# A change to a kernel

A Trainium2 kernel in raw Bass. Each change is traced through the code before it is run; then its result is given, and at the end why.

## The inputs

The reference program's inputs, by name, type and shape:

~~~text
x: float32 [6250, 128]
src: int32 [200000]
dst: int32 [200000]
edge_weight: float32 [200000]
L0_gnn_weight: float32 [3, 128, 128]
L0_gnn_w_ih: float32 [384, 128]
L0_gnn_w_hh: float32 [384, 128]
L0_gnn_b_ih: float32 [384]
L0_gnn_b_hh: float32 [384]
L1_gnn_W0: float32 [128, 128]
L1_gnn_b0: float32 [128]
L1_gnn_W1: float32 [128, 128]
L1_gnn_b1: float32 [128]
L1_gnn_W2: float32 [128, 128]
L1_gnn_b2: float32 [128]
~~~

## The kernel

This version passes the check below. Parts that the changes do not touch are left out, as marked.

~~~python
from contextlib import ExitStack
import concourse.bass as bass
from concourse import mybir
F32 = mybir.dt.float32
I32 = mybir.dt.int32
F16 = mybir.dt.float16
BF16 = mybir.dt.bfloat16
ALU = mybir.AluOpType
ACT = mybir.ActivationFunctionType
P = 128
N_NODES = 6250
N_EDGES = 200000
N_LAYERS = 3
EPS = 1e-5
NORM_BOUND = 12.0
TINY = 2.0 ** -100
EXPONENT = 0x7F800000
MAGNITUDE = 0x7FFFFFFF
ONE_EXP = 1 << 23
BIAS = 127
HALF_TOP = 14
TILES = -(-N_NODES // P)
NODES = TILES * P
FULL = N_NODES // P
TAIL = N_NODES - FULL * P
GROUPS = 14
GW = NODES // GROUPS
SUB = GW // 4
PARTS = GW // SUB
STRIPS = NODES // SUB
SLABS = 7
SH = TILES // SLABS
ROW = TILES * SUB
SIZE = STRIPS * P * ROW
WIN = 2
SLOTS = P
SHARE = SLOTS // WIN
LANES = 112
GATHERS = NODES // WIN // LANES
WINDOWS = GATHERS * LANES
FOREIGN = P
PREPS = 4
PG = GATHERS // PREPS
BATCH = 8
BUFS = 4
WPARTS = 3
STRIP_BATCHES = SUB // WIN // BATCH
STRIPS_PER_GATHER = WIN * LANES // SUB
BATCHES_PER_GATHER = STRIPS_PER_GATHER * STRIP_BATCHES
EB = 125
BLOCKS = N_EDGES // EB
CHUNK = 4
CHUNKS = [(c, min(CHUNK, TILES - c)) for c in range(0, TILES, CHUNK)]
NC = len(CHUNKS)
def gnn_program(nc, x, src, dst, firsts, edge_weight, gnn_w, w_ih, w_hh, b_ih, b_hh,
                W0, b0, W1, b1, W2, b2, out):
    ctx = ExitStack()
    with ctx:
        def sb(name, shape, dt=F32):
            return ctx.enter_context(nc.sbuf_tensor(name, shape, dt))
        def sem(name):
            return ctx.enter_context(nc.semaphore(name))
        adj_w = nc.dram_tensor("adj_w", [SIZE + P], F32).ap()
        adj_c = nc.dram_tensor("adj_c", [SIZE + P], F32).ap()
        adj_h = nc.dram_tensor("adj_h", [SIZE], F16).ap()
        def strip_rows(adj):
            return adj[0:SIZE].rearrange("(u p e) -> u p e", p=P, e=ROW)
        def strips(adj):
            return adj[0:SIZE].rearrange("(u p h c) -> p u h c", p=P, h=TILES, c=SUB)
        xT = sb("xT", [P, NODES])
        shared = sb("shared", [P, NODES + 6 * GW])
        KINDS = 2 + WIN
        transposed = shared[:, 0:KINDS * LANES].rearrange("p (k w) -> p k w", k=KINDS)
        columns = shared[:, KINDS * LANES:KINDS * LANES + (2 + WPARTS * WIN) * LANES].bitcast(BF16)\
            .rearrange("p (b k w) -> p b k w", b=2, k=2 + WPARTS * WIN)
        resT = shared[:, 0:NODES]
        def gate_buffer(i):
            return shared[:, NODES + i * GW:NODES + (i + 1) * GW]
        Y = sb("Y", [P, TILES, P])
# ... lines 80 to 102 left out
        unscale = sb("unscale", [P, 1], I32)
        bases = sb("bases", [LANES, GATHERS])
        n_blocks = sb("n_blocks", [LANES, GATHERS])
        in_block = sb("in_block", [LANES, GATHERS])
        block_i = sb("block_i", [LANES, GATHERS], I32)
        starts = sb("starts", [LANES, GATHERS])
        starts_i = sb("starts_i", [LANES, GATHERS], I32)
        below = sb("below", [LANES, WIN + 1, GATHERS])
        places = sb("places", [LANES, WIN, GATHERS])
        degrees = sb("degrees", [LANES, WIN, GATHERS])
        take = sb("take", [LANES, WIN, GATHERS + 2])
        take_i = sb("take_i", [LANES, WIN, GATHERS + 2], I32)
        take_now = sb("take_now", [LANES, WIN], I32)
        slot_lo = sb("slot_lo", [LANES, WIN, GATHERS + 1])
        slot_hi = sb("slot_hi", [LANES, WIN, GATHERS + 1])
        disorder = sb("disorder", [LANES, PREPS])
        covered = sb("covered", [LANES, 2])
# ... lines 120 to 144 left out
        ps = ctx.enter_context(nc.psum_tensor("ps", [P, 8, 512], F32))
# ... lines 146 to 157 left out
        s_setv = sem("s_setv")
# ... lines 159 to 171 left out
        s_var = sem("s_var")
        s_std = sem("s_std")
        s_rec = sem("s_rec")
        s_spread = sem("s_spread")
        s_norm = sem("s_norm")
        s_res = sem("s_res")
        s_outp = sem("s_outp")
        s_outa = sem("s_outa")
        s_sc = sem("s_sc")
        s_bnd = sem("s_bnd")
        s_yh = sem("s_yh")
        s_mark = sem("s_mark")
        s_tops = sem("s_tops")
        s_out = sem("s_out")
        s_first = sem("s_first")
        s_pv = sem("s_pv")
        s_rows = [sem(f"s_rows{c}") for c in range(PREPS)]
        s_wdst = [sem(f"s_wdst{c}") for c in range(PREPS)]
        s_take = sem("s_take")
        s_wsrc = sem("s_wsrc")
        s_wwgt = sem("s_wwgt")
        s_key = sem("s_key")
        s_cov = sem("s_cov")
        s_flag = sem("s_flag")
        s_colp = sem("s_colp")
        s_cola = sem("s_cola")
        s_colv = sem("s_colv")
        s_hot = sem("s_hot")
        s_zero_hot = sem("s_zero_hot")
        s_hotw = sem("s_hotw")
        s_bmm = sem("s_bmm")
        s_bev = sem("s_bev")
        s_strip = [sem("s_strip0"), sem("s_strip1")]
        s_sfree = sem("s_sfree")
        s_built = sem("s_built")
        s_mark_dve = sem("s_mark_dve")
        s_mark_pool = sem("s_mark_pool")
        s_mark_pe = sem("s_mark_pe")
        GV = 5
        BV = 19
        N_IN = 17
        N_CONST = 20
        AHEAD = 2
        KEY_STEPS = 7
        COL_STEPS = 2 * WPARTS
        KEYS_AT = 2
        SOURCES_AT = 4
        TRANSPOSE_AT = 5
        WEIGHTS_AT = 10
        COLUMNS_AT = 12
        BLOCK_STEPS, START_STEPS, DEGREE_STEPS = PG + 2, 4, 9
        order = [("block", 0)]
        for c in range(1, PREPS):
            order += [("block", c), ("start", c - 1)] + ([("degree", c - 2)] if c > 1 else [])
        order += [("start", PREPS - 1), ("degree", PREPS - 2), ("degree", PREPS - 1)]
        BLOCKS_READY, STARTS_READY, steps = {}, {}, 1
        for kind, c in order:
            steps += {"block": BLOCK_STEPS, "start": START_STEPS, "degree": DEGREE_STEPS}[kind]
            if kind != "degree":
                (BLOCKS_READY if kind == "block" else STARTS_READY)[c] = steps
        PREP_ALL = steps + 9
        START = 1
        FREE = 2
        SC = 9
        SET0 = 1
        SET_ALL = SET0 + NC + 3 + 1
        ring_flat = ring[:, :, :, :, :].rearrange("p s u h c -> p (s u h c)")
        def prep(i, dt=F32, width=GATHERS * SLOTS):
            v = ring_flat[0:LANES, i * GATHERS * SLOTS:i * GATHERS * SLOTS + width]
            return v if dt == F32 else v.bitcast(dt)
        def by_window(v, width=SLOTS):
            return v.rearrange("p (g e) -> p g e", e=width)
        strip_w = ring_flat[:, 0:2 * ROW].rearrange("p (b h c) -> p b h c", b=2, h=TILES)
        strip_h = ring_flat[:, 2 * ROW:3 * ROW].bitcast(F16).rearrange("p (b h c) -> p b h c", b=2, h=TILES)
        y_flat = Y[:, :, :].rearrange("p t f -> p (t f)")
        def buffer_of(par, k):
            return (par * BATCHES_PER_GATHER + k) % BUFS
        def hots(start, width):
            return y_flat[:, start:start + BUFS * BATCH * width // 2].bitcast(BF16)\
                .rearrange("p (b x w) -> p b x w", b=BUFS, w=BATCH)
        hot_lo = hots(0, P)
        after_lo = BUFS * BATCH * P // 2
        hot_key = hots(after_lo, TILES)
        after_key = after_lo + BUFS * BATCH * TILES // 2
        hot_weight = ring_flat[:, 3 * ROW:3 * ROW + BUFS * BATCH * WPARTS * WIN * TILES // 2].bitcast(BF16)\
            .rearrange("p (b x w) -> p b x w", b=BUFS, w=BATCH)
        def weigh(engine, par, k, first, n):
            lanes, cols = slice(k * BATCH, (k + 1) * BATCH), slice(first * WIN, (first + n) * WIN)
            buf = buffer_of(par, k)
            key = hot_key[:, buf, :, :].rearrange("p (o x) w -> p o x w", o=1)
            weight = columns[:, par, 2 + cols.start:2 + cols.stop, lanes].rearrange("p c (o w) -> p c o w", o=1)
            out = hot_weight[:, buf, cols.start * TILES:cols.stop * TILES, :].rearrange("p (c x) w -> p c x w", x=TILES)
            return engine.tensor_tensor(out, key.to_broadcast([P, n * WIN, TILES, BATCH]),
                                        weight.to_broadcast([P, n * WIN, TILES, BATCH]), ALU.mult)
        def stage(i, dt=F32):
            v = y_flat[0:LANES, after_key + i * SLOTS:after_key + (i + 1) * SLOTS]
            return v if dt == F32 else v.bitcast(dt)
        src_now, key_now, lo_now, int_now, from_lo, to_hi = range(6)
        weights_now = (6, 7)
        COLUMN_BANK = 4 * ((TRANSPOSE_AT + 1) % 2)
        ring_h = ring_flat[:, 0:SLABS * GW * SH // 2].bitcast(F16).rearrange(
# ... lines 273 to 276 left out
        def group(t, g):
            return t[:, bass.ds(g * GW, GW)]
        def tile_cols(t, n=1):
            return slice(t * P, (t + n) * P)
        block = ctx.enter_context(nc.Block())
        @block.sync
        def _(sp):
# ... lines 284 to 295 left out
            with sp.If(fits):
                with sp.Fori(0, GATHERS) as t:
                    for b in range(STRIPS_PER_GATHER):
                        u = STRIPS_PER_GATHER * t + b
# ... lines 300 to 304 left out
                        sp.wait_ge(s_strip[b], 32 * (t + 1))
                        sp.sem_inc(s_sfree, 1)
            with sp.Else():
                sp.wait_ge(s_zfill, 1)
# ... lines 309 to 312 left out
                with sp.Fori(0, BLOCKS) as b:
# ... lines 314 to 316 left out
                    for k, (t, a) in enumerate(cols):
                        sp.dma_start(t[:, :], a[edges].rearrange("(p o) -> p o", o=1)).then_inc(s_ld[k], 16)
                    for k, (t, a) in enumerate(((src_r, src), (dst_r, dst), (w_r, edge_weight))):
                        sp.dma_start(t[:, :], a[edges].rearrange("(o e) -> o e", o=1).to_broadcast([EB, EB]))\
                          .then_inc(s_ld[2 + k], 16)
                sp.wait_ge(s_scattered, START + BLOCKS)
            sp.sem_inc(s_built, 1)
            def stream(adj, dest, first):
                with sp.Fori(0, N_LAYERS) as l:
                    with sp.Fori(0, GROUPS) as g:
                        n = (first + l) * GROUPS + g
                        for s in range(SLABS):
                            sp.wait_ge(s_used, SLABS * n + s + 1)
                            sp.dma_start(dest[:, s, :, :, :],
                                         strips(adj)[:, bass.ds(PARTS * g, PARTS), s * SH:(s + 1) * SH, :])\
                              .then_inc(s_slab[s], 16)
# ... lines 333 to 346 left out
        def _(pool):
# ... lines 348 to 363 left out
            pool.memset(x_tops[:, :], NORM_BOUND).then_inc(s_const, 1)
            pool.iota(bases[:, :], pattern=[[WIN * LANES, GATHERS]], base=0, channel_multiplier=WIN,
                      allow_small_or_imprecise_dtypes=True).then_inc(s_const, 1)
            pool.iota(iota_lo[:, :, :], pattern=[[1, P], [0, BATCH]], base=0, channel_multiplier=0,
                      allow_small_or_imprecise_dtypes=True).then_inc(s_const, 1)
            pool.iota(iota_key[:, :, :], pattern=[[1, TILES], [0, BATCH]], base=-FOREIGN, channel_multiplier=0,
                      allow_small_or_imprecise_dtypes=True).then_inc(s_const, 1)
            pool.iota(slot_iota[:, :], pattern=[[1, SHARE]], base=0, channel_multiplier=0,
                      allow_small_or_imprecise_dtypes=True).then_inc(s_const, 1)
            pool.memset(ones[:, :], 1.0).then_inc(s_const, 1)
            pool.memset(take[:, :, :], 0.0).then_inc(s_const, 1)
            pool.memset(slot_lo[:, :, :], 0.0).then_inc(s_const, 1)
            pool.memset(slot_hi[:, :, :], 0.0).then_inc(s_const, 1)
            rows = by_window(prep(3, I32, GATHERS * EB), EB)
            def gather_blocks(c):
                pool.wait_ge(s_pv, BLOCKS_READY[c])
                for g in range(c * PG, (c + 1) * PG):
                    pool.indirect_dma_start(out=rows[:, g, :], out_offset=None, in_=dst.rearrange("(b e) -> b e", e=EB),
                                            in_offset=bass.IndirectOffsetOnAxis(ap=block_i[:, g:g + 1], axis=0))\
                        .then_inc(s_rows[c], 16)
            def gather_destinations(c):
                pool.wait_ge(s_pv, STARTS_READY[c])
                for g in range(c * PG, (c + 1) * PG):
                    pool.indirect_dma_start(out=by_window(prep(1, I32))[:, g, :], out_offset=None,
                                            in_=dst.rearrange("(e o) -> e o", o=1),
                                            in_offset=bass.IndirectOffsetOnAxis(ap=starts_i[:, g:g + 1], axis=0))\
                        .then_inc(s_wdst[c], 16)
            gather_blocks(0)
            for c in range(1, PREPS):
                gather_blocks(c)
                gather_destinations(c - 1)
            gather_destinations(PREPS - 1)
            pool.wait_ge(s_flag, 1)
            fits = pool.value_load(flag[0:1, 0:1], min_val=0, max_val=1)
            with pool.If(fits):
                def gather(arr, dt, to, s):
                    for d in range(WIN):
                        pool.indirect_dma_start(out=stage(to[d], dt)[:, d * SHARE:(d + 1) * SHARE], out_offset=None,
                                                in_=arr.rearrange("(e o) -> e o", o=1),
                                                in_offset=bass.IndirectOffsetOnAxis(ap=take_now[:, d:d + 1], axis=0))\
                            .then_inc(s, 16)
                def gather_sources(t):
                    pool.tensor_copy(take_now[:, :].rearrange("p (d o) -> p d o", o=1), take_i[:, :, bass.ds(t, 1)])\
                        .then_inc(s_take, 1)
                    pool.wait_ge(s_take, t + 1)
                    pool.sem_inc(s_mark_pool, 1)
                    gather(src, I32, (src_now, src_now), s_wsrc)
                pool.wait_ge(s_pv, PREP_ALL)
                pool.wait_ge(s_setp, NC)
                pool.memset(stage(weights_now[0]), 0.0).then_inc(s_zero_hot, 1)
                pool.memset(stage(weights_now[1]), 0.0).then_inc(s_zero_hot, 1)
                pool.wait_ge(s_zero_hot, 2)
                gather_sources(0)
                gather(edge_weight, F32, weights_now, s_wwgt)
                pool.wait_ge(s_key, KEY_STEPS)
                pool.wait_ge(s_colp, 1)
                pool.wait_ge(s_wwgt, 16 * WIN)
                gather_sources(1)
                gather(edge_weight, F32, weights_now, s_wwgt)
                with pool.Fori(0, GATHERS // 2) as i:
                    for par in range(2):
                        t = 2 * i + par
                        pool.wait_ge(s_colv, COL_STEPS * (t + 1))
                        for k in range(BATCHES_PER_GATHER):
                            if k == SOURCES_AT:
                                pool.wait_ge(s_key, KEY_STEPS * (t + 2))
                                pool.wait_ge(s_wwgt, 16 * WIN * (t + 2))
                                pool.sem_inc(s_mark_pool, 1)
                                gather_sources(t + 2)
                            if k == WEIGHTS_AT:
                                pool.wait_ge(s_colp, t + 2)
                                pool.sem_inc(s_mark_pool, 1)
                                gather(edge_weight, F32, weights_now, s_wwgt)
            with pool.Else():
                pool.wait_ge(s_zero, 16 * 2 * STRIPS)
                with pool.Fori(0, BLOCKS) as b:
                    pool.wait_ge(s_bv, START + BV * (b + 1))
                    pool.sem_inc(s_mark_pool, 1)
                    for adj, val, s in ((adj_w, w_sum, s_scw), (adj_c, count, s_scc)):
                        pool.indirect_dma_start(out=adj.rearrange("(e o) -> e o", o=1),
                                                out_offset=bass.IndirectOffsetOnAxis(ap=cell[:, 0:1], axis=0),
                                                in_=val[:, :], in_offset=None, compute_op=ALU.add).then_inc(s, 16)
                    pool.wait_ge(s_scw, 16 * (b + 1))
                    pool.wait_ge(s_scc, 16 * (b + 1))
                    pool.sem_inc(s_scattered, 1)
        @block.tensor
        def _(pe):
            pe.sem_inc(s_used, SLABS)
            pe.sem_inc(s_evac, FREE)
            pe.sem_inc(s_gate, FREE)
            for s in (s_gv, s_rz, s_n, s_ye, s_bv, s_scattered):
                pe.sem_inc(s, START)
            pe.sem_inc(s_bmm, BUFS)
            pe.sem_inc(s_bev, 2 * 2)
            pe.sem_inc(s_sfree, AHEAD)
            pe.sem_inc(s_cent, AHEAD)
            pe.wait_ge(s_const, N_CONST)
            pe.wait_ge(s_in, 16 * N_IN)
            for j, (c, n) in enumerate(CHUNKS):
                if j >= 2:
                    pe.wait_ge(s_setv, SET0 + j - 1)
                for k in range(n):
                    mm = pe.transpose(ps[:, 6 + j % 2, k * P:(k + 1) * P], Y[:, c + k, :], ident[:, :])
                mm.then_inc(s_setp, 1)
            for j in range(9):
                mm = pe.transpose(ps[:, j // 4, (j % 4) * P:(j % 4 + 1) * P], w_raw[:, j, :], ident[:, :])
            mm.then_inc(s_setp, 1)
            def node_major(layer, w):
                for j, (c, n) in enumerate(CHUNKS):
                    pe.wait_ge(s_ye, START + NC * layer + max(j - 1, 0))
                    for k in range(n):
                        mm = pe.matmul(ps[:, 6 + j % 2, k * P:(k + 1) * P], xT[:, tile_cols(c + k)], w,
                                       start=True, stop=True)
                    mm.then_inc(s_yp, 1)
                pe.wait_ge(s_ye, START + NC * layer + NC)
                pe.sem_inc(s_mark_pe, 1)
            def aggregate(n, bank, last=True):
                pe.wait_ge(s_evac, n + 1)
                for s in range(SLABS):
                    pe.wait_ge(s_slab[s], 16 * (n + 1))
                    for k in range(SH):
                        h = s * SH + k
                        mm = pe.matmul(ps[:, bank, 0:GW], Y[:, h, :], ring[:, s, :, k, :],
                                       start=(h == 0), stop=(last and h == TILES - 1))
                    mm.then_inc(s_used, 1)
            def gates(n, par, g):
                xg = xT[:, bass.ds(g * GW, GW)]
                pe.wait_ge(s_evac, FREE + n + 1)
                pe.wait_ge(s_rz, START + 2 * n)
                pe.wait_ge(s_gv, START + GV * n)
                for bank, c in ((2, 0), (3, 1)):
                    pe.matmul(ps[:, bank, 0:GW], wT[:, c, :], aggS[par], start=True, stop=False)
                    pe.matmul(ps[:, bank, 0:GW], wT[:, 3 + c, :], xg, start=False, stop=True)
                pe.matmul(ps[:, 4, 0:GW], wT[:, 2, :], aggS[par], start=True, stop=True)
                pe.matmul(ps[:, 5, 0:GW], wT[:, 5, :], xg, start=True, stop=True).then_inc(s_gate, 1)
# ... lines 499 to 505 left out
            with pe.If(fits):
                def slots_to_partitions(t, bank):
                    pe.wait_ge(s_key, KEY_STEPS * (t + 1))
                    pe.wait_ge(s_wwgt, 16 * WIN * (t + 1))
                    for kind, v in enumerate((key_now, lo_now) + weights_now):
                        mm = pe.transpose(ps[:, bank, kind * LANES:(kind + 1) * LANES], stage(v), ident[0:LANES, 0:LANES])
                    mm.then_inc(s_colp, 1)
                slots_to_partitions(0, COLUMN_BANK)
                pe.wait_ge(s_cola, 1)
                with pe.Fori(0, GATHERS // 2) as i:
                    for par in range(2):
                        t = 2 * i + par
                        for k in range(BATCHES_PER_GATHER):
                            n = BATCHES_PER_GATHER * t + k
                            bank, buf = 4 * (k % 2), buffer_of(par, k)
                            pe.wait_ge(s_bev, 2 * (n + 1))
# ... lines 522 to 524 left out
                            if k == TRANSPOSE_AT + 1:
                                pe.wait_ge(s_cola, t + 2)
                            pe.wait_ge(s_hot, 3 * n + 3)
                            for w in range(BATCH):
# ... lines 529 to 532 left out
                            for w in range(BATCH):
                                sums = ps[:, bank + WIN + w // 4, w % 4 * WIN * TILES:(w % 4 + 1) * WIN * TILES]
                                for part in range(WPARTS):
                                    cols = slice(part * WIN * TILES, (part + 1) * WIN * TILES)
                                    mm = pe.matmul(sums, hot_lo[:, buf, :, w], hot_weight[:, buf, cols, w],
                                                   start=(part == 0), stop=(part == WPARTS - 1))
                            mm.then_inc(s_bmm, 1)
            pe.wait_ge(s_built, 1)
# ... lines 541 to 577 left out
            with pe.If(fits):
                with pe.Fori(0, N_LAYERS) as l:
# ... lines 580 to 593 left out
                    pe.wait_ge(s_ye, START + NC * layer + NC)
                    pe.sem_inc(s_mark_pe, 1)
                    with pe.Fori(0, GROUPS // 2) as i:
                        for par in range(2):
                            n = n0 + 2 * i + par
                            pe.wait_ge(s_evac, n + 1)
                            for s in range(SLABS):
                                pe.wait_ge(s_slab[s], 16 * (n + 1))
                                for k in range(SH):
                                    for part in (Y_high, Y_low):
                                        mm = pe.matmul(ps[:, par, 0:GW], part[:, s * SH + k, :], ring_h[:, s, :, k, :],
                                                       start=(s == 0 and k == 0 and part is Y_high), stop=False)
                                mm.then_inc(s_used, 1)
                            pe.matmul(ps[:, par, 0:GW], wcur[:, :], group(xT, 2 * i + par),
# ... lines 608 to 630 left out
        def _(act):
# ... lines 632 to 645 left out
            def evac(n, par):
                act.wait_ge(s_used, SLABS * (n + 2))
                act.wait_ge(s_gate, n + 1)
                act.activation(aggS[par], ps[:, par, 0:GW], ACT.Copy).then_inc(s_evac, 1)
            def update(n):
                act.wait_ge(s_gate, FREE + n + 1)
                act.wait_ge(s_gv, START + GV * n)
                act.activation(r_t, ps[:, 2, 0:GW], ACT.Sigmoid, bias=brz[:, 0:1]).then_inc(s_rz, 1)
                act.activation(z_t, ps[:, 3, 0:GW], ACT.Sigmoid, bias=brz[:, 1:2]).then_inc(s_rz, 1)
                act.wait_ge(s_gv, START + GV * n + 2)
                act.activation(n_t, t_t, ACT.Tanh).then_inc(s_n, 1)
            act.wait_ge(s_flag, 1)
            fits = act.value_load(flag[0:1, 0:1], min_val=0, max_val=1)
            with act.If(fits):
                def take_columns(t):
                    act.wait_ge(s_colp, t + 1)
                    act.activation(transposed,
                                   ps[:, COLUMN_BANK, 0:KINDS * LANES].rearrange("p (k w) -> p k w", k=KINDS), ACT.Copy)\
                       .then_inc(s_cola, 1)
                take_columns(0)
                with act.Fori(0, GATHERS // 2) as i:
                    for par in range(2):
                        t = 2 * i + par
                        for k in range(BATCHES_PER_GATHER):
                            if k == TRANSPOSE_AT:
                                act.wait_ge(s_colv, COL_STEPS * (t + 1))
                                take_columns(t + 1)
                            n = BATCHES_PER_GATHER * t + k
                            b, part = divmod(k, STRIP_BATCHES)
                            if part == 0:
                                act.wait_ge(s_sfree, STRIPS_PER_GATHER * t + b + 1)
                            act.wait_ge(s_bmm, BUFS + n + 1)
                            bank = 4 * (k % 2)
                            cols = slice(part * BATCH * WIN, (part + 1) * BATCH * WIN)
                            act.activation(strip_h[:, b, :, cols].rearrange("p h (w d) -> p d w h", d=WIN),
                                           ps[:, bank:bank + 2, 0:BATCH * TILES].rearrange("p d (w h) -> p d w h", h=TILES),
# ... lines 682 to 699 left out
            def layer_norm(which):
                with act.Fori(0, GROUPS) as g:
                    act.wait_ge(s_cent, AHEAD + which * GROUPS + g + 1)
                    act.activation(group(y_flat, g), group(xT, g), ACT.Square).then_inc(s_sq, 1)
                act.wait_ge(s_var, which + 1)
                act.activation(y_flat[:, 0:GW], ps[:, 2, 0:GW], ACT.Sqrt, bias=eps_t[:, 0:1]).then_inc(s_std, 1)
# ... lines 706 to 738 left out
        def _(dve):
            dve.memset(Y[:, FULL, :], 0.0).then_inc(s_setv, 1)
            dve.wait_ge(s_const, N_CONST)
            prepared = [0]
            def prep_step(ins):
                prepared[0] += 1
                ins.then_inc(s_pv, 1)
                dve.wait_ge(s_pv, prepared[0])
            dve.wait_ge(s_first, 16)
            firsts_f = prep(5, F32, BLOCKS)
            prep_step(dve.tensor_copy(firsts_f, prep(4, I32, BLOCKS)))
            rows = by_window(prep(3, I32, GATHERS * EB), EB)
            def base_of(part, width):
                return bases[:, part].rearrange("p (g o) -> p g o", o=1).to_broadcast([LANES, PG, width])
            def prepare_block(c, part):
                for g in range(c * PG, (c + 1) * PG):
                    prep_step(dve.tensor_scalar(prep(0, F32, BLOCKS), firsts_f, bases[:, g:g + 1], 0.0, ALU.is_lt,
                                                ALU.add, accum_out=n_blocks[:, g:g + 1]))
                prep_step(dve.tensor_scalar(n_blocks[:, part], n_blocks[:, part], -1.0, 0.0, ALU.add, ALU.max))
                prep_step(dve.tensor_copy(block_i[:, part], n_blocks[:, part]))
            def prepare_start(c, part):
                dve.wait_ge(s_rows[c], 16 * PG)
                less = by_window(prep(4, F32, PG * EB), EB)
                prep_step(dve.tensor_tensor(less, rows[:, part, :], base_of(part, EB), ALU.is_lt))
                prep_step(dve.tensor_reduce(in_block[:, part], less, mybir.AxisListType.X, ALU.add))
                prep_step(dve.scalar_tensor_tensor(out=starts[:, part], in0=n_blocks[:, part], scalar=float(EB),
                                                   in1=in_block[:, part], op0=ALU.mult, op1=ALU.add))
                prep_step(dve.tensor_scalar(starts_i[:, part], starts[:, part], float(N_EDGES - SLOTS), None, ALU.min))
            def prepare_degree(c, part):
                dve.wait_ge(s_wdst[c], 16 * PG)
                rel, less = by_window(prep(2, F32, PG * SLOTS)), by_window(prep(4, F32, PG * SLOTS))
                prep_step(dve.tensor_tensor(rel, by_window(prep(1, I32))[:, part, :], base_of(part, SLOTS),
                                            ALU.subtract))
                for d in range(WIN + 1):
                    prep_step(dve.tensor_scalar(less, rel, float(d), None, ALU.is_lt))
                    prep_step(dve.tensor_reduce(below[:, d, part], less, mybir.AxisListType.X, ALU.add))
                falls = less[:, :, 0:SLOTS - 1]
                prep_step(dve.tensor_tensor(falls, rel[:, :, 0:SLOTS - 1], rel[:, :, 1:SLOTS], ALU.is_gt))
                prep_step(dve.tensor_scalar(falls, falls, 1.0, 0.0, ALU.mult, ALU.add, accum_out=disorder[:, c:c + 1]))
            for kind, c in order:
                part = slice(c * PG, (c + 1) * PG)
                {"block": prepare_block, "start": prepare_start, "degree": prepare_degree}[kind](c, part)
            real = slice(0, GATHERS)
            prep_step(dve.tensor_scalar(starts[:, :], starts[:, :], float(N_EDGES - SLOTS), None, ALU.min))
            prep_step(dve.tensor_tensor(places[:, :, :], below[:, 0:WIN, :],
                                        starts[:, :].rearrange("p (o g) -> p o g", o=1)
                                        .to_broadcast([LANES, WIN, GATHERS]), ALU.add))
            prep_step(dve.tensor_tensor(degrees[:, :, :], below[:, 1:WIN + 1, :], below[:, 0:WIN, :], ALU.subtract))
            prep_step(dve.tensor_scalar(take[:, :, real], places[:, :, :], float(N_EDGES - SHARE), None, ALU.min))
            prep_step(dve.tensor_copy(take_i[:, :, :], take[:, :, :]))
            prep_step(dve.tensor_tensor(slot_lo[:, :, real], places[:, :, :], take[:, :, real], ALU.subtract))
            prep_step(dve.tensor_tensor(slot_hi[:, :, real], slot_lo[:, :, real], degrees[:, :, :], ALU.add))
            prep_step(dve.tensor_scalar(degrees[:, :, :], degrees[:, :, :], float(SHARE), 0.0, ALU.min, ALU.add,
                                        accum_out=covered[:, 0:1]))
            prep_step(dve.tensor_scalar(disorder[:, :], disorder[:, :], float(-1), 0.0, ALU.mult, ALU.add,
                                        accum_out=covered[:, 1:2]))
            assert prepared[0] == PREP_ALL
            dve.wait_ge(s_cov, 1)
            dve.tensor_scalar(flag[:, :], ps[0:1, 4, 0:1], float(N_EDGES), None, ALU.is_equal).then_inc(s_flag, 1)
            dve.wait_ge(s_flag, 1)
            dve.wait_ge(s_setp, NC + 1)
            dve.tensor_tensor(brz[:, :], bih[:, 0:2], bhh[:, 0:2], ALU.add).then_inc(s_setv, 1)
            fits = dve.value_load(flag[0:1, 0:1], min_val=0, max_val=1)
            with dve.If(fits):
                def by_share(v):
                    return v.rearrange("p (d e) -> p d e", e=SHARE)
                def make_keys(t):
                    made = [0]
                    def key_step(ins):
                        made[0] += 1
                        ins.then_inc(s_key, 1)
                        dve.wait_ge(s_key, KEY_STEPS * t + made[0])
                    def edge_of(bounds):
                        return bounds[:, :, bass.ds(t, 1)].to_broadcast([LANES, WIN, SHARE])
                    slot = slot_iota[:, :].rearrange("p (o e) -> p o e", o=1).to_broadcast([LANES, WIN, SHARE])
                    key_step(dve.tensor_tensor(by_share(stage(from_lo)), slot, edge_of(slot_lo), ALU.is_ge))
                    key_step(dve.tensor_tensor(by_share(stage(to_hi)), slot, edge_of(slot_hi), ALU.is_lt))
                    key_step(dve.tensor_tensor(stage(to_hi), stage(to_hi), stage(from_lo), ALU.mult))
                    dve.wait_ge(s_wsrc, 16 * WIN * (t + 1))
                    key_step(dve.tensor_scalar(stage(int_now, I32), stage(src_now, I32), 7, None,
                                               ALU.logical_shift_right))
                    key_step(dve.scalar_tensor_tensor(out=stage(key_now), in0=stage(to_hi), scalar=float(-FOREIGN),
                                                      in1=stage(int_now, I32), op0=ALU.mult, op1=ALU.add))
                    key_step(dve.tensor_scalar(stage(int_now, I32), stage(src_now, I32), P - 1, None, ALU.bitwise_and))
                    key_step(dve.tensor_copy(stage(lo_now), stage(int_now, I32)))
                    assert made[0] == KEY_STEPS
                def make_columns(t, par):
                    made = [0]
                    def col_step(ins):
                        made[0] += 1
                        ins.then_inc(s_colv, 1)
                        dve.wait_ge(s_colv, COL_STEPS * t + made[0])
                    dve.wait_ge(s_cola, t + 1)
                    rest = transposed[:, 2:KINDS, :]
                    col_step(dve.tensor_copy(columns[:, par, 0:2, :], transposed[:, 0:2, :]))
                    for p in range(WPARTS):
                        part = columns[:, par, 2 + p * WIN:2 + (p + 1) * WIN, :]
                        col_step(dve.tensor_copy(part, rest))
                        if p < WPARTS - 1:
                            col_step(dve.tensor_tensor(rest, rest, part, ALU.subtract))
                    assert made[0] == COL_STEPS
                make_keys(0)
                make_columns(0, 0)
                with dve.Fori(0, GATHERS // 2) as i:
                    for par in range(2):
                        t = 2 * i + par
                        for k in range(BATCHES_PER_GATHER):
                            if k == KEYS_AT:
                                dve.wait_ge(s_colp, t + 1)
                                make_keys(t + 1)
                            if k == COLUMNS_AT:
                                make_columns(t + 1, 1 - par)
                            n = BATCHES_PER_GATHER * t + k
                            dve.wait_ge(s_bmm, n + 1)
                            for hot, iota, kind in ((hot_key, iota_key, 0), (hot_lo, iota_lo, 1)):
                                values = columns[:, par, kind, k * BATCH:(k + 1) * BATCH]\
                                    .rearrange("p (o w) -> p o w", o=1).to_broadcast(list(iota.shape))
                                dve.tensor_tensor(hot[:, buffer_of(par, k), :, :], iota[:, :, :], values, ALU.is_equal)\
                                   .then_inc(s_hot, 1)
                            dve.wait_ge(s_hot, 3 * n + 1)
                            weigh(dve, par, k, 0, WPARTS).then_inc(s_hot, 1)
                dve.wait_ge(s_wsrc, 16 * WIN * (GATHERS + 2))
                dve.wait_ge(s_wwgt, 16 * WIN * (GATHERS + 2))
            with dve.Else():
                dve.memset(ring_flat[:, 0:ROW], 0.0).then_inc(s_zfill, 1)
                with dve.Fori(0, BLOCKS) as b:
                    for s in s_ld:
                        dve.wait_ge(s, 16 * (b + 1))
                    dve.wait_ge(s_scattered, START + b)
                    done = [0]
                    def step(ins):
                        done[0] += 1
                        ins.then_inc(s_bv, 1)
                        if done[0] < BV:
                            dve.wait_ge(s_bv, START + BV * b + done[0])
                    strip, major, minor, col, rep, keep, m1, m2 = (scal[:, i:i + 1] for i in range(8))
                    step(dve.tensor_scalar(same[:, :], src_r[:, :], src_c[:, 0:1], None, ALU.is_equal))
                    step(dve.scalar_tensor_tensor(out=both[:, :], in0=dst_r[:, :], scalar=dst_c[:, 0:1], in1=same[:, :],
                                                  op0=ALU.is_equal, op1=ALU.mult))
                    for other, acc in ((w_r, w_sum), (both, count), (earlier, n_before)):
                        step(dve.tensor_tensor_reduce(junk[:, :], both[:, :], other[:, :], 1.0, 0.0, ALU.mult, ALU.add,
                                                      acc[:, :]))
                    step(dve.tensor_scalar(lo_i[:, :], src_c[:, :], P - 1, None, ALU.bitwise_and))
                    step(dve.tensor_scalar(hi_i[:, :], src_c[:, :], 7, None, ALU.logical_shift_right))
                    step(dve.tensor_scalar(m1, dst_c[:, :], 1.0, None, ALU.mult))
                    step(dve.tensor_scalar(tjunk[:, :], thresholds[:, :], m1, 0.0, ALU.is_le, ALU.add,
                                           accum_out=strip))
                    step(dve.scalar_tensor_tensor(out=major, in0=strip, scalar=float(P), in1=lo_i[:, :],
                                                  op0=ALU.mult, op1=ALU.add))
                    step(dve.scalar_tensor_tensor(out=col, in0=strip, scalar=float(-SUB), in1=dst_c[:, :],
                                                  op0=ALU.mult, op1=ALU.add))
                    step(dve.scalar_tensor_tensor(out=minor, in0=hi_i[:, :], scalar=float(SUB), in1=col,
                                                  op0=ALU.mult, op1=ALU.add))
                    step(dve.tensor_scalar(rep, n_before[:, :], 0.0, None, ALU.is_gt))
                    step(dve.tensor_scalar(keep, n_before[:, :], 0.0, None, ALU.is_equal))
                    step(dve.tensor_scalar(m1, major, float(ROW), keep, ALU.mult, ALU.mult))
                    step(dve.scalar_tensor_tensor(out=part_i[:, 0:1], in0=rep, scalar=float(SIZE), in1=m1,
                                                  op0=ALU.mult, op1=ALU.add))
                    step(dve.tensor_scalar(m2, minor, keep, None, ALU.mult))
                    step(dve.scalar_tensor_tensor(out=part_i[:, 1:2], in0=rep, scalar=row_id[:, 0:1], in1=m2,
                                                  op0=ALU.mult, op1=ALU.add))
                    dve.sem_inc(s_mark_dve, 1)
                    step(dve.tensor_tensor(cell[:, :], part_i[:, 0:1], part_i[:, 1:2], ALU.add))
                    assert done[0] == BV
            dve.wait_ge(s_built, 1)
            dve.wait_ge(s_setv, SET_ALL)
            dve.tensor_copy(resT, xT[:, :]).then_inc(s_setv, 1)
            dve.wait_ge(s_setv, SET_ALL + 1)
            def take_node_major(layer):
                for j, (c, n) in enumerate(CHUNKS):
                    dve.wait_ge(s_yp, NC * layer + j + 1)
                    dve.tensor_copy(Y[:, c:c + n, :], ps[:, 6 + j % 2, 0:n * P].rearrange("p (c f) -> p c f", f=P))\
                       .then_inc(s_ye, 1)
            with dve.Fori(0, N_LAYERS) as l:
                take_node_major(l)
                with dve.Fori(0, GROUPS) as g:
# ... lines 915 to 924 left out
                    dve.wait_ge(s_n, START + n + 1)
                    dve.tensor_tensor(xg, xg, n_t, ALU.subtract).then_inc(s_gv, 1)
                    dve.wait_ge(s_gv, START + GV * n + 3)
                    dve.wait_ge(s_rz, START + 2 * n + 2)
# ... lines 929 to 931 left out
            def layer_norm(which):
                with dve.Fori(0, GROUPS) as g:
                    dve.tensor_tensor(group(xT, g), group(xT, g), group(resT, g), ALU.add).then_inc(s_sum, 1)
                with dve.Fori(0, GROUPS // 2) as i:
                    for par in range(2):
                        g = 2 * i + par
                        dve.wait_ge(s_mean, which * GROUPS + g + 1)
                        dve.tensor_tensor(group(xT, g), group(xT, g), ps[:, par, 0:GW], ALU.subtract)\
                           .then_inc(s_cent, 1)
                dve.wait_ge(s_std, which + 1)
# ... lines 942 to 947 left out
            with dve.If(fits):
                with dve.Fori(0, N_LAYERS) as l:
                    layer = N_LAYERS + l
                    dve.wait_ge(s_evac, FREE + layer * GROUPS)
                    scaled = [0]
                    def sc_step(ins, wait=True):
                        scaled[0] += 1
                        ins.then_inc(s_sc, 1)
                        if wait:
                            dve.wait_ge(s_sc, SC * l + scaled[0])
                    def one(t):
                        return t[:, bass.ds(2 * N_LAYERS + l, 1), :].rearrange("p o f -> p (o f)")
# ... lines 960 to 970 left out
                    sc_step(dve.tensor_copy(bcur[:, :], bg[:, bass.ds(l, 1)]), wait=False)
                    assert scaled[0] == SC
                    for j, (c, n) in enumerate(CHUNKS):
                        dve.wait_ge(s_yh, NC * l + j + 1)
                        dve.tensor_tensor(Y_low[:, c:c + n, :],
                                          ps[:, 4 + j % 4, 0:n * P].rearrange("p (t f) -> p t f", f=P),
                                          Y_high[:, c:c + n, :], ALU.subtract).then_inc(s_ye, 1)
                    with dve.Fori(0, GROUPS) as g:
                        dve.wait_ge(s_evac, FREE + layer * GROUPS + g + 1)
                        dve.sem_inc(s_mark, 1)
                        dve.tensor_reduce(x_tops[:, bass.ds(g, 1)], group(xT, g), mybir.AxisListType.X, ALU.max)\
                           .then_inc(s_tops, 1)
# ... lines 983 to 992 left out
_INS = ['x', 'src', 'dst', 'firsts', 'edge_weight', 'L0_gnn_weight', 'L0_gnn_w_ih', 'L0_gnn_w_hh', 'L0_gnn_b_ih', 'L0_gnn_b_hh',
        'L1_gnn_W0', 'L1_gnn_b0', 'L1_gnn_W1', 'L1_gnn_b1', 'L1_gnn_W2', 'L1_gnn_b2']
def kernel(**inputs):
# ... lines 996 to 1002 left out
    for name in _INS:
        a = _np.ascontiguousarray(inputs[name])
        arrays[f"in_{name}"] = a
        args.append(nc.dram_tensor(f"in_{name}", a.shape, _mybir.dt.from_np(a.dtype), kind="ExternalInput").ap())
    args.append(nc.dram_tensor("out_0", (N_NODES, P), _mybir.dt.float32, kind="ExternalOutput").ap())
# ... lines 1008 to 1011 left out
~~~

## The check

Each version is built for the chip and then run in the instruction-level simulator with its race detector on. The run must end, and the outputs must be finite and agree with the reference within bounds. A version can fail by a data race, a semaphore race, a deadlock, NaN or inf, wrong values, a read of memory that it has not written, or a refusal by the build. The simulator fills memory that was never written with NaN and refuses most reads of bytes that still belong to an earlier tile.

## Change 1, to the kernel above

~~~diff
--- before.py
+++ after.py
@@ -215,10 +215,7 @@
         KEY_STEPS = 7
         COL_STEPS = 2 * WPARTS
         KEYS_AT = 2
-        SOURCES_AT = 4
         TRANSPOSE_AT = 5
-        WEIGHTS_AT = 10
-        COLUMNS_AT = 12
         BLOCK_STEPS, START_STEPS, DEGREE_STEPS = PG + 2, 4, 9
         order = [("block", 0)]
         for c in range(1, PREPS):
@@ -408,6 +405,23 @@
                     pool.wait_ge(s_take, t + 1)
                     pool.sem_inc(s_mark_pool, 1)
                     gather(src, I32, (src_now, src_now), s_wsrc)
+                def make_columns(t, par):
+                    made = [0]
+                    def col_step(ins):
+                        made[0] += 1
+                        ins.then_inc(s_colv, 1)
+                        pool.wait_ge(s_colv, COL_STEPS * t + made[0])
+                        pool.sem_inc(s_mark_pool, 1)
+                    pool.wait_ge(s_cola, t + 1)
+                    pool.sem_inc(s_mark_pool, 1)
+                    rest = transposed[:, 2:KINDS, :]
+                    col_step(pool.tensor_copy(columns[:, par, 0:2, :], transposed[:, 0:2, :]))
+                    for p in range(WPARTS):
+                        part = columns[:, par, 2 + p * WIN:2 + (p + 1) * WIN, :]
+                        col_step(pool.tensor_copy(part, rest))
+                        if p < WPARTS - 1:
+                            col_step(pool.tensor_tensor(rest, rest, part, ALU.subtract))
+                    assert made[0] == COL_STEPS
                 pool.wait_ge(s_pv, PREP_ALL)
                 pool.wait_ge(s_setp, NC)
                 pool.memset(stage(weights_now[0]), 0.0).then_inc(s_zero_hot, 1)
@@ -415,25 +429,23 @@
                 pool.wait_ge(s_zero_hot, 2)
                 gather_sources(0)
                 gather(edge_weight, F32, weights_now, s_wwgt)
+                pool.wait_ge(s_wwgt, 16 * WIN)
                 pool.wait_ge(s_key, KEY_STEPS)
+                gather_sources(1)
                 pool.wait_ge(s_colp, 1)
-                pool.wait_ge(s_wwgt, 16 * WIN)
-                gather_sources(1)
                 gather(edge_weight, F32, weights_now, s_wwgt)
+                make_columns(0, 0)
                 with pool.Fori(0, GATHERS // 2) as i:
                     for par in range(2):
                         t = 2 * i + par
-                        pool.wait_ge(s_colv, COL_STEPS * (t + 1))
-                        for k in range(BATCHES_PER_GATHER):
-                            if k == SOURCES_AT:
-                                pool.wait_ge(s_key, KEY_STEPS * (t + 2))
-                                pool.wait_ge(s_wwgt, 16 * WIN * (t + 2))
-                                pool.sem_inc(s_mark_pool, 1)
-                                gather_sources(t + 2)
-                            if k == WEIGHTS_AT:
-                                pool.wait_ge(s_colp, t + 2)
-                                pool.sem_inc(s_mark_pool, 1)
-                                gather(edge_weight, F32, weights_now, s_wwgt)
+                        pool.wait_ge(s_key, KEY_STEPS * (t + 2))
+                        pool.wait_ge(s_wwgt, 16 * WIN * (t + 2))
+                        pool.sem_inc(s_mark_pool, 1)
+                        gather_sources(t + 2)
+                        pool.wait_ge(s_colp, t + 2)
+                        pool.sem_inc(s_mark_pool, 1)
+                        gather(edge_weight, F32, weights_now, s_wwgt)
+                        make_columns(t + 1, 1 - par)
             with pool.Else():
                 pool.wait_ge(s_zero, 16 * 2 * STRIPS)
                 with pool.Fori(0, BLOCKS) as b:
@@ -822,32 +834,15 @@
                     key_step(dve.tensor_scalar(stage(int_now, I32), stage(src_now, I32), P - 1, None, ALU.bitwise_and))
                     key_step(dve.tensor_copy(stage(lo_now), stage(int_now, I32)))
                     assert made[0] == KEY_STEPS
-                def make_columns(t, par):
-                    made = [0]
-                    def col_step(ins):
-                        made[0] += 1
-                        ins.then_inc(s_colv, 1)
-                        dve.wait_ge(s_colv, COL_STEPS * t + made[0])
-                    dve.wait_ge(s_cola, t + 1)
-                    rest = transposed[:, 2:KINDS, :]
-                    col_step(dve.tensor_copy(columns[:, par, 0:2, :], transposed[:, 0:2, :]))
-                    for p in range(WPARTS):
-                        part = columns[:, par, 2 + p * WIN:2 + (p + 1) * WIN, :]
-                        col_step(dve.tensor_copy(part, rest))
-                        if p < WPARTS - 1:
-                            col_step(dve.tensor_tensor(rest, rest, part, ALU.subtract))
-                    assert made[0] == COL_STEPS
                 make_keys(0)
-                make_columns(0, 0)
                 with dve.Fori(0, GATHERS // 2) as i:
                     for par in range(2):
                         t = 2 * i + par
+                        dve.wait_ge(s_colv, COL_STEPS * (t + 1))
                         for k in range(BATCHES_PER_GATHER):
                             if k == KEYS_AT:
                                 dve.wait_ge(s_colp, t + 1)
                                 make_keys(t + 1)
-                            if k == COLUMNS_AT:
-                                make_columns(t + 1, 1 - par)
                             n = BATCHES_PER_GATHER * t + k
                             dve.wait_ge(s_bmm, n + 1)
                             for hot, iota, kind in ((hot_key, iota_key, 0), (hot_lo, iota_lo, 1)):
~~~

### Trace

1. Hunks in order.
   - Constants: `SOURCES_AT`, `WEIGHTS_AT` and `COLUMNS_AT` go; `KEYS_AT = 2` and `TRANSPOSE_AT = 5` stay.
   - Pool: a new `make_columns(t, par)` reads and writes `transposed`, writes `columns`, increments and waits on `s_colv`, waits on `s_cola`, and increments `s_mark_pool`.
   - Pool prologue: `gather_sources(1)` now precedes the `s_colp` wait, and `make_columns(0, 0)` is added.
   - Pool loop: the `s_colv` wait and the k loop go. What remains is sources, weights, then `make_columns(t + 1, 1 - par)`.
   - DVE: its `make_columns` and both calls go, and a wait `s_colv >= COL_STEPS * (t + 1)` opens each trip.

2. Sizes: NODES = 49*128 = 6272, GATHERS = 6272/2/112 = 28, KINDS = 4, COL_STEPS = 6, KEY_STEPS = 7. One `make_columns` performs 1 + 3 copies and 2 subtractions, which is 6, so the assert holds. `transposed` is `shared` columns 0 to 447. `columns` is 8*112 = 896 fp32 words, columns 448 to 1343.

3. Are the operands legal on the Pool engine? Both `transposed` and `columns` lie in the `shared` SBUF tensor. On the way to the columns, PSUM is read by ACT alone, in `take_columns`. The ops are `tensor_copy` and `tensor_tensor`, fp32 to bf16 and fp32 minus bf16, and both input patterns start at partition 0. Nothing here touches PSUM.

4. Are consecutive Pool operations ordered? The Trainium skill's GPSIMD page warns that successive Pool instructions are not a barrier between cores. Here `pool.wait_ge(s_colv, COL_STEPS * t + made[0])` follows each step, so each subtraction finishes before the next copy reads `rest`. This closes.

5. Prologue: does moving `gather_sources(1)` ahead of `s_colp >= 1` overwrite live bytes? It writes `take_now` and `src_now`. `take_now` was read by the gathers for t = 0. The weights are waited for at 16*WIN = 32, and the sources are covered because `make_keys(0)` waits on `s_wsrc` before it completes `s_key` 7. `src_now` was read only by `make_keys(0)`, and PE transposes `key_now`, `lo_now` and the two weight stages. The next weight gather still follows `pool.wait_ge(s_colp, 1)`. The lines that close this are `pool.wait_ge(s_wwgt, 16 * WIN)` and `pool.wait_ge(s_key, KEY_STEPS)`.

6. First trip, t = 0. Pool has finished `make_columns(0, 0)`, so `s_colv` = 6. DVE waits for 6, runs batches 0 and 1, then `make_keys(1)` takes `s_key` to 14. Pool waits for 14 and for `s_wwgt` 64, gathers sources 2, waits for `s_colp` 2, gathers weights 2, and then waits for `s_cola` 2. ACT at k = 5 waits for `s_colv` 6, which is met, then for `s_colp` 2, and writes `transposed`. Pool then makes columns 1 in parity 1 and `s_colv` reaches 12. DVE needs 12 only at t = 1. PE's transpose call is partly left out (lines 522 to 524), but its printed helper needs only `s_key` and `s_wwgt`. No printed cycle exists.

7. Could Pool overwrite `columns` of parity 1-par while DVE still reads it for trip t-1? Take t = 5: Pool writes columns 6 (parity 0), last read by DVE in trip 4. Pool has waited for `s_key` 49, from `make_keys(6)` at k = 2 of DVE's trip 5. Before that, batch 0 of trip 5 executes `dve.wait_ge(s_hot, 3 * n + 1)`. Each batch adds three, so 3n+1 covers the last `weigh` of trip 4. The parity buffer is free, and this closes.

8. Can ACT overwrite `transposed` while Pool still subtracts in it? ACT at k = 5 of trip t waits for `s_colv >= 6(t+1)`, the completion of Pool's columns t, before `take_columns(t + 1)`. Pool starts on the new contents only after `s_cola >= t + 2`. Both directions close.

9. Can a wait on `s_colv` be met by the wrong increments? Pool alone increments it, with a wait after each step. Increments for t+1 require `s_cola` t+2, which ACT gives only after passing its own `s_colv` wait. DVE's wait at trip t precedes `make_keys(t+1)`, on which Pool's next columns depend. The counts are sound.

10. Last trip, t = 27, i = 13, par = 1. Pool waits for `s_key` 203, gathers sources 29 (`take_i` has 30 columns, so index 29 is inside), waits for `s_colp` 29, gathers weights, and runs `make_columns(28, 0)` after `s_cola` 29. `s_colv` ends at 174. Who waits for 174? DVE's last wait is 6*28 = 168. ACT's last wait, at k = 5 of trip 27, is also 168. Pool's own wait reaches 174, but no other engine takes anything from it on the printed lines.

11. Who touches those bytes next? After the branch DVE runs `dve.wait_ge(s_built, 1)`, `dve.wait_ge(s_setv, SET_ALL)`, then `dve.tensor_copy(resT, xT[:, :])`. `resT` is `shared[:, 0:NODES]`, columns 0 to 6271, which covers all 1344 columns of `transposed` and `columns`. Previously DVE made columns 28 itself at k = 12 of trip 27 and waited on `s_colv` up to 174, which ordered this copy after them.

12. Does another wait order them now? DVE's closing waits `s_wsrc` and `s_wwgt` at 32*30 = 960 cover gathers that Pool issues before `make_columns(28, 0)`; they say nothing of its six later operations. `s_built` comes from SP after `s_strip` reaches its last counts, whose data come from ACT's batches. Those need PE and DVE batches of trip 27, which use columns 27, not 28. ACT's `take_columns(28)` precedes Pool's work and does not follow it. `s_setv` is counted in setup, and its printed increments are DVE's. SP's lines 300 to 304 are left out, but the chain of printed strip work has no need of columns 28. `s_mark_pool` is only incremented on the printed lines.

13. Is the last `make_columns` perhaps harmless because it will be done long before? It usually finishes while DVE runs the remaining batches, so the values may come out right. Still, no semaphore joins Pool's final writes of `columns` and `transposed` to DVE's write of `resT`. The pair is a write against a write on the same SBUF bytes by two engines, and the race detector judges it by its ordering edges.

14. Weighing: operand legality, the prologue order, parity reuse, `s_colv` counts and liveness all close. The fault that remains is the unjoined tail: `make_columns(28, 0)` on Pool against `dve.tensor_copy(resT, xT[:, :])`. The missing edge is there on every schedule, though wrong bytes would be rare. The forecast is a data race reported on `shared`. What could save the version is an ordering edge in the lines left out.

Verdict before the run: it fails with a data race (chance of passing: 10 in 100).

### Result

The version failed with a data race.

~~~text
RaceCondition: Single-core race (core 0)
WRITE(shared) without proper synchronization with prior op READ(shared) which is Pool instruction #402, but this WRITE is only synchronized with Pool instructions through #397.
Prior Instruction I-906 :  PL TensorCopy out=[dt.bfloat16@shared_set+896:[[17920, 128], [1, 224]]] in=[dt.float32@shared_set:[[8960, 128], [1, 224]]]  update:S[s_colv]++1
Current Instruction I-5201 : DVE TensorCopy wait:S[s_setv]>=18 out=[dt.float32@shared_set:[[8960, 128], [1, 6272]]] in=[dt.float32@xT_set:[[6272, 128], [1, 6272]]]  update:S[s_setv]++1
~~~

## Trying a fix

Step 12 found this fault: Pool #402 is the first copy in `make_columns(28, 0)`, reading `transposed`; DVE's `resT` WRITE I-5201 knows Pool only through #397. DVE needs the final `s_colv` count, 6*29 = 174, inside the `fits` branch, since the other branch makes no columns.

~~~diff
--- before.py
+++ after.py
@@ -855,4 +855,5 @@
                 dve.wait_ge(s_wsrc, 16 * WIN * (GATHERS + 2))
                 dve.wait_ge(s_wwgt, 16 * WIN * (GATHERS + 2))
+                dve.wait_ge(s_colv, COL_STEPS * (GATHERS + 1))
             with dve.Else():
                 dve.memset(ring_flat[:, 0:ROW], 0.0).then_inc(s_zfill, 1)
~~~

All six operations of columns 28 finish before 174 is reached, so their reads and writes precede the `resT` copy. Pool needs `s_cola` 29 and `s_colp` 29, neither of which depends on DVE passing the new wait, so no cycle appears. Nothing increments `s_colv` beyond 174. The remaining risk is a second fault behind the first, in the left-out lines or in the values that Pool rounds; the printed handshakes make that unlikely. Chance of passing: 90 in 100.

The patched version passed the check.

The pass confirms that the missing order was the `s_colv` count of columns 28; the patched version was not run on a chip. The patch cures the fault. It gives up only the overlap of Pool's last `make_columns` with what DVE does after the branch. The same wait in SP's `fits` branch, ahead of `sp.sem_inc(s_built, 1)`, would also order the copy, but no run tested it.

## Why change 1 failed

The deciding rule is in the Trainium skill's architecture overview: engines run in parallel and synchronize only through semaphores. Before the change DVE made columns 28 itself and waited on `s_colv` after each step, so its own later copy into `resT` needed no further wait. A run of the failing version on a chip could give wrong values: a late Pool step would write into `resT` and spoil the residual (not run).

The trace in hindsight. The forecast before the run was right. Steps 10 to 12 decided it: `s_colv` ends at 174, DVE waits only for 168, and `resT` covers the same bytes.

Step 13 says "The pair is a write against a write". Such pairs exist, but the step misses the reported one, which is Pool's read of `transposed` in the first copy against DVE's write. Pool's writes in that last call are also unordered, but the message does not report them.

The result settles the doubt in step 14 about left-out lines: no unseen edge orders the pair. Step 12 also leaned on SP's left-out lines. The patched version's pass agrees with steps 7 to 9 on parity reuse and counts, in the simulator only.

To carry over. When work on a shared buffer moves from one engine to another, check every later use of those bytes by a different engine, the one after the extra final iteration included: where either access is a write, it must be ordered after the new engine's last access, by a wait of its own or through another engine. Here that means the count 174 rather than 168.
